# A change to a kernel

A Trainium2 kernel in raw Bass. Each change is traced through the code before it is run; then its result is given, and at the end why.

## The inputs

From the reference program:

~~~python
kernel_name = 'mk_seq_preln_d1_jaxref_r2_d8caa2'
_drawn_inputs = setup_inputs
def setup_inputs(seed: int=0):
    np.random.seed(seed)
    _w = jnp.asarray
    def _L0_attn_setup():
        import jax, jax.numpy as jnp
        import numpy as np
        EMBED_DIM = 512
        NUM_HEADS = 16
        HEAD_DIM = EMBED_DIM // NUM_HEADS
        FEATURE_EPS = 1e-06
        DEN_EPS = 1e-06
        key = jax.random.key(seed)
        k_x, k_qw, k_qb, k_ow, k_ob = jax.random.split(key, 5)
        b, l = (2, 1024)
        x = jax.random.normal(k_x, (b, l, EMBED_DIM), dtype=jnp.float32)
        s = 1.0 / np.sqrt(EMBED_DIM)
        qkv_w = jax.random.uniform(k_qw, (3 * EMBED_DIM, EMBED_DIM), minval=-s, maxval=s, dtype=jnp.float32)
        qkv_b = jax.random.uniform(k_qb, (3 * EMBED_DIM,), minval=-s, maxval=s, dtype=jnp.float32)
        out_w = jax.random.uniform(k_ow, (EMBED_DIM, EMBED_DIM), minval=-s, maxval=s, dtype=jnp.float32)
        out_b = jax.random.uniform(k_ob, (EMBED_DIM,), minval=-s, maxval=s, dtype=jnp.float32)
        return {'x': x, 'qkv_w': qkv_w, 'qkv_b': qkv_b, 'out_w': out_w, 'out_b': out_b}
    _L0_attn_in = _L0_attn_setup()
    def _L0_ffn_setup():
        import jax, jax.numpy as jnp
        import numpy as np
        EPS = 1e-05
        key = jax.random.key(seed)
        kx, kw, kb = jax.random.split(key, 3)
        B, S, K, N = (8, 4096, 512, 512)
        x = jax.random.normal(kx, (B, S, K), dtype=jnp.float32)
        W = jax.random.normal(kw, (N, K), dtype=jnp.float32) * 0.02
        weight_scale = jnp.maximum(jnp.max(jnp.abs(W), axis=1, keepdims=True) / 127.0, EPS)
        weight_int8 = jnp.clip(jnp.round(W / weight_scale), -128, 127).astype(jnp.int8)
        bias = jax.random.normal(kb, (N,), dtype=jnp.float32) * 0.01
        return {'x': x, 'weight_int8': weight_int8, 'weight_scale': weight_scale, 'bias': bias}
    _L0_ffn_in = _L0_ffn_setup()
    _d = {'L0_attn_x': _L0_attn_in['x'], 'L0_attn_qkv_w': _L0_attn_in['qkv_w'], 'L0_attn_qkv_b': _L0_attn_in['qkv_b'], 'L0_attn_out_w': _L0_attn_in['out_w'], 'L0_attn_out_b': _L0_attn_in['out_b'], 'L0_ffn_weight_int8': _L0_ffn_in['weight_int8'], 'L0_ffn_weight_scale': _L0_ffn_in['weight_scale'], 'L0_ffn_bias': _L0_ffn_in['bias']}
    _x0 = _d['L0_attn_x']
    _d['L0_attn_x'] = jax.random.normal(jax.random.fold_in(jax.random.key(seed), 1), (8, 1024, 512), dtype=_x0.dtype)
    del _x0
    return _d
def setup_inputs(seed=0):
    import zlib
    import numpy as np
    out = dict(_drawn_inputs(seed))
    spreads = {}
    factors = {'L0_attn_qkv_b': 3.677, 'L0_ffn_bias': 6.282}
    for name, (base, spread) in spreads.items():
        noise = np.random.default_rng([zlib.crc32(name.encode()), seed]).standard_normal(out[name].shape)
        drawn = base * np.exp(spread * noise) if base else spread * noise
        out[name] = jnp.asarray(drawn.astype(out[name].dtype))
    for name, factor in factors.items():
        out[name] = (out[name] * factor).astype(out[name].dtype)
    return out
~~~

## The kernel

This version passes the check below. Parts that the changes do not touch are left out, as marked.

~~~python
from contextlib import ExitStack
import numpy as np
import concourse.bass as bass
from concourse import mybir
ALU = mybir.AluOpType
ACT = mybir.ActivationFunctionType
AX = mybir.AxisListType
F32 = mybir.dt.float32
F32R = mybir.dt.float32r
BF16 = mybir.dt.bfloat16
F16 = mybir.dt.float16
I8 = mybir.dt.int8
I32 = mybir.dt.int32
P = 128
LN_EPS = 1e-05
FEATURE_EPS = 1e-06
DEN_EPS = 1e-06
# ... lines 18 to 23 left out
def build(nc, x, qkv_wt, qkv_b, qk_b, out_wt, out_b, ffn_wt, ffn_scale, ffn_bias, out):
    B, L, E = x.shape
    HEADS = 16
    D = E // HEADS
    EC = E // P
    CHUNK = P
    CB = L // CHUNK
    GROUP = 2
    GT = GROUP * CHUNK
    N = B * CB
    HG = HEADS // 4
    QK = 2 * HG
    VW = D + 1
# ... lines 37 to 51 stand in the diff
    x_t = x.rearrange("b (c p) e -> (b c) p e", p=P)
    out_t = out.rearrange("b (c p) e -> (b c) p e", p=P)
    x1_spill = nc.dram_tensor("x1_spill", (N, P, E), F32, kind="Internal").ap()
    def tile_of(dram, n):
        return dram[n] if isinstance(n, int) else dram[bass.ds(n, 1)].rearrange("a p e -> (a p) e")
    with ExitStack() as top:
        def sem(name):
            return top.enter_context(nc.semaphore(name))
        def buf(stack, name, shape, dt=F32):
            return stack.enter_context(nc.sbuf_tensor(name, shape, dt))
        ident = buf(top, "ident", [P, P])
# ... lines 63 to 68 left out
        RING = 2 * CB
        x1_ring = buf(top, "x1_ring", [P, RING, E])
# ... lines 71 to 75 left out
        pool_consts = sem("pool_consts")
# ... lines 77 to 88 left out
        qk_hi_done = sem("qk_hi_done")
        qk_lo_done = sem("qk_lo_done")
        stacked = [sem("keys_stacked"), sem("queries_stacked")]
# ... lines 92 to 96 left out
        xn_ready = sem("xn_ready")
        xb_ready = sem("xb_ready")
        xt_ready = sem("xt_ready")
        xt_hi_done = sem("xt_hi_done")
# ... lines 101 to 107 stand in the diff
        sc_copied = sem("sc_copied")
        sc_low = sem("sc_low")
# ... lines 110 to 113 left out
        squares_ready = [sem("squares_ready"), sem("last_squares_ready")]
        sums_ready = sem("sums_ready")
# ... lines 116 to 129 stand in the diff
        op_ready = sem("op_ready")
        x1_ready = sem("x1_ready")
# ... lines 132 to 134 left out
        def upto(b, c, per=1, k=None):
            return (b * CB + c) * per + (per if k is None else k)
        def upto_inner(b, c, per=1, k=None):
            return (b * (CB - 1) + c) * per + (per if k is None else k)
# ... lines 139 to 143 left out
        with ExitStack() as one:
# ... lines 145 to 157 left out
            t1 = buf(one, "t1", [P, GROUP])
            t2 = buf(one, "t2", [P, GROUP])
# ... lines 160 to 180 stand in the diff
            ones_bf = buf(one, "ones_bf", [P, P], BF16)
            sums = buf(one, "sums", [P, 4])
            bounds = buf(one, "bounds", [P, 4])
            largest = buf(one, "largest", [P, 3])
            powers = buf(one, "powers", [P, 3])
            inverse = buf(one, "inverse", [P, 3])
            qk_scale = buf(one, "qk_scale", [P, 2])
            w_scale = buf(one, "w_scale", [P, 3])
            wo_bound = buf(one, "wo_bound", [P, 1])
            wo_power = buf(one, "wo_power", [P, 1])
            wo_inverse = buf(one, "wo_inverse", [P, 1])
# ... lines 192 to 204 stand in the diff
            at_hi = buf(one, "at_hi", [P, EC, P], F16)
            at_lo = buf(one, "at_lo", [P, EC, P], F16)
            stats2 = buf(one, "stats2", [P, 6])
            recent_stats = buf(one, "recent_stats", [P, CB, 4])
            def bank(name, shape):
                return one.enter_context(nc.psum_tensor(name, shape, F32))
            unit = bank("unit", [P, 2, 512])
            sc = bank("sc", [P, 2, HG, CHUNK])
            o = bank("o", [P, 2, 512])
            st = bank("st", [P, 512])
            misc = bank("misc", [P, 512])
            UNITS = [[("xt", 0)] + [("qk", i) for i in range(2, QK)],
                     [("xt", 1), ("v", 0), ("v", 1), ("qk", 0), ("qk", 1)]]
            order = UNITS[0] + UNITS[1]
            unit_bank = {u: n % 2 for n, u in enumerate(order)}
            assert len(order) % 2 == 0
            def projections_of(c, last):
                units = [(c // GROUP + (2 if u in UNITS[1] and u[0] == "qk" else 1), u) for u in UNITS[c % GROUP][1:]]
# ... lines 223 to 226 left out
            def _(sp):
                def load_x(c):
                    sp.dma_start(xs[:, c, :], x_t[c]).then_inc(x_loaded[c], 16)
                load_x(0)
                load_x(1)
                for i in range(EC):
                    sp.dma_start(stage[:, i, :], qkv_wt[i * P:(i + 1) * P, :]).then_inc(w_loaded[i], 16)
                sp.dma_start(wo_stage, out_wt.rearrange("(c p) n -> p c n", p=P)).then_inc(wo_loaded, 16)
                for c in range(2, CB):
                    load_x(c)
                def store_x1(b, c):
# ... lines 238 to 258 stand in the diff
                            for t in range(RING):
                                sp.dma_start(x1[t], x1_spill[t]).then_inc(x1_loaded[t], 16)
                def move_x(b, c, first, last):
# ... lines 262 to 267 left out
                    sp.wait_ge(x1_stored[p], (b if c == 0 else b + 1) * 16)
                    sp.wait_ge(x1_read, upto(b, c - 1))
                    sp.dma_start(xs[:, p, :], tile_of(x_t, b * CB + (c - 1 + CB))).then_inc(x_loaded[p], 16)
                batches(sp, body)
                for c in range(CB):
                    sp.wait_ge(x1_stored[c], 16 * (B - 1))
# ... lines 274 to 283 stand in the diff
                    pool.wait_ge(xn_ready, upto(b, c))
                    pool.tensor_tensor(xs[:, c % CB, :], xs[:, c % CB, :], o_bias[:, :], ALU.add).then_inc(xb_ready, 1)
                pool.wait_ge(consts_loaded[3], 16)
                pool.tensor_tensor(bias_squares, bias_row, bias_row, ALU.mult).then_inc(bias_squared, 1)
# ... lines 288 to 304 stand in the diff
                    split_values(0, j)
                def body(b, first, last):
                    for c in range(CB):
                        for r in range(4):
                            pool.wait_ge(sc_low, upto(b, c, 4, r + 1))
                            pool.nop(nofuse=True)
                            for am in (am_hi, am_lo):
                                ins = pool.affine_select(out=am[:, r, :, :], in_=am[:, r, :, :], compare_op=ALU.is_ge,
                                                         fill=0.0, base=0, pattern=[[0, HG], [1, CHUNK]],
                                                         channel_multiplier=-1)
                            ins.then_inc(masked, 1)
                        if not (last and c >= CB - AHEAD):
# ... lines 317 to 325 stand in the diff
            @block.tensor
            def _(pe):
                last_user = [None, None]
                def take_bank(b, kind, c, i):
                    n = unit_bank[(kind, c % GROUP if kind == "xt" else i)]
# ... lines 331 to 340 left out
                def transpose_x(b, c):
                    dst = take_bank(b, "xt", c, 0)
                    pe.wait_ge(xn_ready, upto(b, c))
                    for i in range(EC):
                        mm = pe.transpose(dst[:, i * P:(i + 1) * P], xn[:, c % GROUP, i * P:(i + 1) * P], ident[:, :])
                    mm.then_inc(xt_ready, 1)
                def project_qk(b, g, i):
# ... lines 348 to 351 left out
                    terms = [(k, wp, xp) for k in range(EC) for wp, xp in ((w_hi, xt_hi), (w_hi, xt_lo), (w_lo, xt_hi))]
                    for n, (k, wp, xp) in enumerate(terms):
                        mm = pe.matmul(dst[:, 0:GT], wp[:, k, f:f + P], xp[:, g % 2, k, :],
                                       start=(n == 0), stop=(n == len(terms) - 1))
                    mm.then_inc(qk_ready, 1)
                def project_v(b, g, j):
                    dst = take_bank(b, "v", GROUP * g + j, j)
                    terms = [(k, wp, xp) for k in range(EC) for wp, xp in ((w_hi, xt_hi), (w_lo, xt_hi), (w_hi, xt_lo))]
                    for n, (k, wp, xp) in enumerate(terms):
                        mm = pe.matmul(dst, xp[:, g % 2, k, j * P:(j + 1) * P], wp[:, k, 2 * E:3 * E],
# ... lines 362 to 365 left out
                def place(c):
                    return (c // GROUP) % 2, slice(c % GROUP * P, (c % GROUP + 1) * P)
                def scores(b, c, r, first):
                    par, at = place(c)
                    if r == 0:
                        n = b * (CB // GROUP) + c // GROUP + 1
                        pe.wait_ge(stacked[0], n * STACK_DMAS * 16)
                        pe.wait_ge(stacked[1], n * STACK_DMAS * 16)
                    if not (first and c == 0 and r < 2):
                        pe.wait_ge(sc_low, upto(b, c, 4, r - 1))
                    for g in range(HG):
                        h = r * HG + g
                        mm = pe.matmul(sc[:, r % 2, g, :], stack[0:3 * D, par, 0, h, at], stack[0:3 * D, par, 1, h, at],
                                       start=True, stop=True)
# ... lines 380 to 387 stand in the diff
                    mm.then_inc(at_ready, 1)
                def project_out(b, c):
                    pe.wait_ge(at_lo_done, upto(b, c))
                    terms = [(k, wp, xp) for k in range(EC) for wp, xp in ((wo_hi, at_hi), (wo_lo, at_hi), (wo_hi, at_lo))]
# ... lines 392 to 404 stand in the diff
                        pe.wait_ge(attn_ready, upto(b, c - 1, 2, half + 1))
                    if half == 0:
                        pe.wait_ge(v_lo_done, upto(b, c))
# ... lines 408 to 420 stand in the diff
                            mm = pe.matmul(o[:, half, n * VW:(n + 1) * VW], am[:, h % 4, h // 4, :],
                                           vp[:, par, c % GROUP, h, :], start=clear,
                                           stop=(n == HB - 1 and am is am_lo), skip_group_check=True)
                            clear = False
# ... lines 425 to 441 stand in the diff
                for i in range(EC + 1):
# ... lines 443 to 445 left out
                    term = squares[:, (i - 1) % 2, :] if i > 0 else bias_squares
                    for n, dst in enumerate(sum_banks):
                        mm = pe.matmul(dst, ones_bf[0:rows, :], term[0:rows, n * E:(n + 1) * E],
# ... lines 449 to 451 left out
                for k in range(EC):
                    mm = pe.matmul(misc[:, :], ones_bf[:, :], wo_squares[:, k, :], start=(k == 0), stop=(k == EC - 1))
# ... lines 454 to 466 left out
                def body(b, first, last):
# ... lines 468 to 470 left out
                    for c in range(CB):
# ... lines 472 to 486 left out
                            projections(1)
# ... lines 488 to 495 stand in the diff
                        outputs(b, c, 1, first)
# ... lines 497 to 505 left out
            def _(act):
# ... lines 507 to 515 left out
                def split_x(b, c):
                    act.wait_ge(xt_ready, upto(b, c))
                    act.activation(xt_hi[:, (c // GROUP) % 2, :, c % GROUP * P:(c % GROUP + 1) * P],
                                   unit[:, unit_bank[("xt", c % GROUP)], :].rearrange("p (c n) -> p c n", c=EC),
                                   ACT.Copy).then_inc(xt_hi_done, 1)
# ... lines 521 to 537 stand in the diff
                                   ACT.Copy).then_inc(v_hi_done, 1)
                def copy_scores(b, c, r, first):
                    if r == 0 and not (first and c == 0):
# ... lines 541 to 546 stand in the diff
                                   ACT.Copy).then_inc(at_hi_done, 1)
# ... lines 548 to 560 left out
                for n in (1, 0, 2):
                    act.activation(w_hi[:, :, n * E:(n + 1) * E], stage[:, :, n * E:(n + 1) * E], ACT.Copy,
                                   scale=w_scale[:, n:n + 1]).then_inc(w_hi_done, 1)
# ... lines 564 to 574 left out
                split_qk(0, 0, range(4, QK))
# ... lines 576 to 578 left out
                act.activation(wo_hi[:, :, :], wo_stage, ACT.Copy, scale=wo_scale[:, 0:1]).then_inc(wo_hi_done, 1)
                for j in range(GROUP):
                    split_values(0, j)
# ... lines 582 to 588 stand in the diff
                        if not (last and c >= CB - AHEAD):
                            split_x(b, c + AHEAD)
                        more = not (last and c // GROUP + 1 >= CB // GROUP)
                        todo = [(g, u[1]) for g, u in projections_of(c, last) if u[0] == "qk"]
# ... lines 593 to 611 left out
                            ln_root(b, c // GROUP + 3)
# ... lines 613 to 626 stand in the diff
                            act.wait_ge(consts_loaded[6], 16)
                            act.activation(ffn_w[:, :, :], ffn_i8.bitcast(I8), ACT.Copy).then_inc(ffn_w_ready, 1)
# ... lines 629 to 631 left out
            def _(dve):
# ... lines 633 to 662 left out
                def split_x(b, c):
                    par, at = (c // GROUP) % 2, slice(c % GROUP * P, (c % GROUP + 1) * P)
                    dve.wait_ge(xt_hi_done, upto(b, c))
                    dve.tensor_tensor(xt_lo[:, par, :, at], unit[:, unit_bank[("xt", c % GROUP)], :].rearrange("p (c n) -> p c n", c=EC),
                                      xt_hi[:, par, :, at], ALU.subtract).then_inc(xt_lo_done, 1)
                def finish_values(b, g, i):
                    dve.wait_ge(v_ready, upto(b, GROUP * g + i))
                    dve.tensor_tensor(v1[:, g % 2, i, :, 0:D],
                                      unit[:, unit_bank[("v", i)], :].rearrange("p (h d) -> p h d", h=HEADS),
                                      v_bias_scaled[:, :].rearrange("p (h d) -> p h d", h=HEADS), ALU.add).then_inc(v_done, 1)
# ... lines 673 to 684 stand in the diff
                                             in1=am_hi[:, r, :, :], op0=ALU.mult, op1=ALU.subtract).then_inc(sc_low, 1)
                def split_attn(b, c):
                    dve.wait_ge(at_hi_done, upto(b, c))
                    dve.tensor_tensor(at_lo[:, :, :], misc[:, :].rearrange("p (c n) -> p c n", c=EC),
                                      at_hi[:, :, :], ALU.subtract).then_inc(at_lo_done, 1)
# ... lines 690 to 702 left out
                def keep_stats(b):
                    dve.wait_ge(x1_read, upto(b, CB - 1))
                    dst = all_stats[:, b] if isinstance(b, int) else all_stats[:, bass.ds(b, 1)].rearrange("p a c s -> p (a c) s")
                    dve.tensor_copy(dst, recent_stats[:, :, :]).then_inc(batch_stats, 1)
# ... lines 707 to 713 stand in the diff
                def normalise(b, c, half, first):
                    if half == 0 and not (first and c == 0):
                        dve.wait_ge(at_ready, upto(b, c - 1))
                    dve.wait_ge(rden_ready, upto(b, c, 2, half + 1))
                    dve.tensor_tensor(attn[:, half * HB:(half + 1) * HB, :],
                                      o[:, half, 0:HB * VW].rearrange("p (h w) -> p h w", w=VW)[:, :, 0:D],
                                      rden[:, half, :].unsqueeze(2).to_broadcast([P, HB, D]), ALU.mult).then_inc(attn_ready, 1)
# ... lines 721 to 735 stand in the diff
                    split_x(0, c)
                dve.wait_ge(w_loaded[EC - 1], 16)
                dve.wait_ge(sums_ready, EC - 1)
                dve.tensor_tensor(squares[:, (EC - 1) % 2, :], stage[:, EC - 1, :], stage[:, EC - 1, :], ALU.mult
# ... lines 740 to 744 left out
                def step(ins):
                    n[0] += 1
                    ins.then_inc(power_step, 1)
                    dve.wait_ge(power_step, n[0])
                dve.wait_ge(bounds_ready, 1)
                step(dve.tensor_scalar(largest[:, 0:2], bounds[:, 0:2], FEATURE_EPS, None, ALU.add))
# ... lines 751 to 757 stand in the diff
                for k, at in enumerate((slice(0, HG), slice(HG, QK))):
                    step(dve.tensor_scalar(qk_bias_scaled[:, at], qk_bias[:, at], qk_scale[:, k:k + 1], None, ALU.mult))
                assert n[0] == FEATURE_STEPS
                for i, k in enumerate((1, 0, 2)):
                    dve.wait_ge(w_hi_done, i + 1)
                    dve.scalar_tensor_tensor(out=w_lo[:, :, k * E:(k + 1) * E], in0=stage[:, :, k * E:(k + 1) * E],
# ... lines 764 to 773 stand in the diff
                dve.wait_ge(wo_sums_ready, 1)
                dve.tensor_reduce(sums[:, 3:4], misc[:, :], AX.X, ALU.max).then_inc(wo_sums_read, 1)
                m = [0]
                def out_of(ins):
                    m[0] += 1
                    ins.then_inc(out_step, 1)
                    dve.wait_ge(out_step, m[0])
                dve.wait_ge(wo_bound_ready, 1)
                out_of(dve.tensor_scalar(wo_bound[:, :], wo_bound[:, :], SMALLEST, None, ALU.max))
                out_of(dve.tensor_scalar(wo_power[:, :].bitcast(I32), wo_bound[:, :].bitcast(I32), EXPONENT_BITS, None, ALU.bitwise_and))
# ... lines 784 to 797 stand in the diff
                dve.scalar_tensor_tensor(out=wo_lo[:, :, :], in0=wo_stage, scalar=wo_scale[:, 0:1], in1=wo_hi[:, :, :],
                                         op0=ALU.mult, op1=ALU.subtract).then_inc(wo_lo_done, 1)
                ln_moments(0, 2, True)
                ln_normalise(0, 2)
                def body(b, first, last):
                    for c in range(CB):
# ... lines 804 to 842 left out
                        if c < CB - 1:
# ... lines 844 to 849 stand in the diff
                residual(B - 1, CB - 1)
                x1_moments(B - 1, CB - 1)
                keep_stats(B - 1)
        with ExitStack() as two:
            ROUNDS = N // RING
            DEEP = 4
# ... lines 856 to 889 left out
            tp = [two.enter_context(nc.psum_tensor(f"tp{i}", [P, EC, P], F32)) for i in range(DEEP)]
# ... lines 891 to 938 left out
            def _(pool):
                pool.memset(one_row[:, :], 0.0).then_inc(one_row_ready, 1)
                pool.wait_ge(one_row_ready, 1)
                for r in range(3):
                    at = (0, 2 * P // 4, 3 * P // 4)[r]
# ... lines 944 to 958 left out
            def _(pe):
                def transpose(i, t, first):
                    pe.wait_ge(u_ready, seen(i, t))
                    if not (first and t < DEEP):
                        pe.wait_ge(xq_t_ready, seen(i, t - DEEP))
                    for k in range(EC):
                        mm = pe.transpose(tp[t % DEEP][:, k, :], u[:, t % DEEP, k * P:(k + 1) * P], ident[:, :])
                    mm.then_inc(tp_ready, 1)
# ... lines 967 to 1017 left out
                def step(ins):
                    n[0] += 1
                    ins.then_inc(step2, 1)
# ... lines 1021 to 1094 left out
def kernel(L0_attn_x, L0_attn_qkv_w, L0_attn_qkv_b, L0_attn_out_w, L0_attn_out_b, L0_ffn_weight_int8,
# ... lines 1096 to 1099 left out
    E = L0_attn_x.shape[-1]
# ... lines 1101 to 1112 left out
    ins = [nc.dram_tensor(name, a.shape, mybir.dt.from_np(a.dtype), kind="ExternalInput").ap() for name, a in arrays.items()]
# ... lines 1114 to 1117 left out
~~~

## The check

Each version is built for the chip and then run in the instruction-level simulator with its race detector on. The run must end, and the outputs must be finite and agree with the reference within bounds. A version can fail by a data race, a semaphore race, a deadlock, NaN or inf, wrong values, a read of memory that it has not written, or a refusal by the build. The simulator fills memory that was never written with NaN and refuses most reads of bytes that still belong to an earlier tile.

## Change 1, to the kernel above

~~~diff
--- before.py
+++ after.py
@@ -37,15 +37,19 @@
     HB = HEADS // 2
     AHEAD = 2 * GROUP
     STACK_DMAS = 3 * 4
+    KEY_DMAS = 2 * GROUP * HG
     LN_STEPS = 5
-    WEIGHT_STEPS = 5
-    FEATURE_STEPS = 8
+    WEIGHT_STEPS = 6
+    FEATURE_STEPS = 9
     POWER_STEPS = 14
     OUT_STEPS = 6
     X_TOP = 2.0 ** 4
     W_TOP = 2.0 ** 10
     QK_TOP = X_TOP * W_TOP
-    V_TOP = X_TOP * W_TOP
+    WV_TOP = 2.0 ** 5
+    V_TOP = X_TOP * WV_TOP
+    V_ONE = 2.0 ** 9
+    AT_TOP = 2.0 ** 14
     OUT_TOP = 2.0 ** 10
     SCORE_TOP = 2.0 ** 13
     SCORE_FACTOR = SCORE_TOP / (D * QK_TOP ** 2)
@@ -101,7 +105,6 @@
         xt_lo_done = sem("xt_lo_done")
         qk_ready = sem("qk_ready")
         qk_done = sem("qk_done")
-        q_eps_done = sem("q_eps_done")
         v_ready = sem("v_ready")
         v_done = sem("v_done")
         sc_ready = sem("sc_ready")
@@ -116,14 +119,15 @@
         sums_read = sem("sums_read")
         bounds_ready = sem("bounds_ready")
         power_step = sem("power_step")
-        kn_ready = sem("kn_ready")
-        kn_copied = sem("kn_copied")
+        keys_turned = sem("keys_turned")
         o_ready = sem("o_ready")
         den_ready = sem("den_ready")
         rden_ready = sem("rden_ready")
         attn_ready = sem("attn_ready")
         st_ready = sem("st_ready")
-        s_updated = sem("s_updated")
+        s_added = sem("s_added")
+        s_hi_done = sem("s_hi_done")
+        s_lo_done = sem("s_lo_done")
         at_ready = sem("at_ready")
         at_hi_done = sem("at_hi_done")
         at_lo_done = sem("at_lo_done")
@@ -160,21 +164,23 @@
             rstd = buf(one, "rstd", [P, GROUP])
             xt_hi = buf(one, "xt_hi", [P, 2, EC, GT], F16)
             xt_lo = buf(one, "xt_lo", [P, 2, EC, GT], F16)
-            q_t = buf(one, "q_t", [P, 2, HG, GT])
-            k_t = buf(one, "k_t", [P, 2, HG, GT])
+            f_t = buf(one, "f_t", [P, QK, GT])
             v1 = buf(one, "v1", [P, 2, GROUP, HEADS, VW])
             v_hi = buf(one, "v_hi", [P, 2, GROUP, HEADS, VW], F16)
             v_lo = buf(one, "v_lo", [P, 2, GROUP, HEADS, VW], F16)
             am_hi = buf(one, "am_hi", [P, 4, HG, CHUNK], F16)
             am_lo = buf(one, "am_lo", [P, 4, HG, CHUNK], F16)
-            qk_hi = buf(one, "qk_hi", [P, QK, GT], F16)
-            qk_lo = buf(one, "qk_lo", [P, QK, GT], F16)
+            qk_hi = buf(one, "qk_hi", [P, 2, QK, GT], F16)
+            qk_lo = buf(one, "qk_lo", [P, 2, QK, GT], F16)
+            kn_hi = buf(one, "kn_hi", [P, 2, GROUP, HG, P], F16)
+            kn_lo = buf(one, "kn_lo", [P, 2, GROUP, HG, P], F16)
             stack = buf(one, "stack", [P, 2, 2, HEADS, GT], F16)
             slab = stack[:, :, :, :, :].rearrange("p b a h t -> p (b a h t)")
             stage = slab.bitcast(F32)[:, 0:3 * EC * E].rearrange("p (c n) -> p c n", c=EC)
             wo_stage = slab.bitcast(F32)[:, 3 * EC * E:4 * EC * E].rearrange("p (c n) -> p c n", c=EC)
-            squares = q_t[:, :, :, :].rearrange("p a g t -> p (a g t)").bitcast(BF16)[:, 0:6 * E].rearrange("p (a n) -> p a n", a=2)
-            bias_row = k_t[:, :, :, :].rearrange("p a g t -> p (a g t)")[0:1, 0:3 * E]
+            spare = x1_ring[:, :, :].rearrange("p t e -> p (t e)")
+            squares = spare[:, 0:3 * E].bitcast(BF16).rearrange("p (a n) -> p a n", a=2)
+            bias_row = spare[0:1, 4 * E:7 * E]
             bias_squares = am_hi[:, :, :, :].rearrange("p a g t -> p (a g t)").bitcast(BF16)[0:1, 0:3 * E]
             wo_squares = am_lo[:, :, :, :].rearrange("p a g t -> p (a g t)").bitcast(BF16).rearrange("p (c n) -> p c n", c=EC)
             ffn_i8 = slab.bitcast(I32)[:, 0:E].rearrange("p (c n) -> p c n", c=EC)
@@ -192,13 +198,13 @@
             wo_scale = buf(one, "wo_scale", [P, 1])
             out_unscale = buf(one, "out_unscale", [P, 1])
             eps_scaled = buf(one, "eps_scaled", [P, 2])
-            kn_eps = buf(one, "kn_eps", [P, 1])
             a_scale = buf(one, "a_scale", [P, 1])
             v_scale = buf(one, "v_scale", [P, 1])
             den_eps = buf(one, "den_eps", [P, 1])
             v_bias_scaled = buf(one, "v_bias_scaled", [P, E])
-            kn = buf(one, "kn", [P, HG, P])
             state = buf(one, "state", [P, HG, 4, VW])
+            s_hi = buf(one, "s_hi", [P, HG, 4, VW], F16)
+            s_lo = buf(one, "s_lo", [P, HG, 4, VW], F16)
             den = buf(one, "den", [P, 2, HB])
             rden = buf(one, "rden", [P, 2, HB])
             attn = buf(one, "attn", [P, HEADS, D])
@@ -238,21 +244,34 @@
                     sp.wait_ge(x1_ready, upto(b, c))
                     sp.dma_start(tile_of(x1_spill, b * CB + c), xs[:, c % CB, :]).then_inc(x1_stored[c % CB], 16)
                 def stack_parts(b, g, kq):
-                    units = slice(kq * HG, (kq + 1) * HG)
+                    units, par = slice(kq * HG, (kq + 1) * HG), g % 2
                     for s, part in (((0, qk_hi), (1, qk_hi), (2, qk_lo)), ((0, qk_hi), (2, qk_hi), (1, qk_lo)))[kq]:
                         sp.wait_ge(qk_hi_done if part is qk_hi else qk_lo_done,
                                    upto(b, GROUP * g, QK // GROUP, (kq + 1) * HG))
                         for r in range(4):
                             sp.dma_start(stack[s * D:(s + 1) * D, g % 2, kq, r * HG:(r + 1) * HG, :],
-                                         part[r * D:(r + 1) * D, units, :]).then_inc(stacked[kq], 16)
+                                         part[r * D:(r + 1) * D, par, units, :]).then_inc(stacked[kq], 16)
+                def turn_keys(b, g, first):
+                    if not first:
+                        sp.wait_ge(st_ready, (b * (CB - 1) + (GROUP * (g - 1) if g > 0 else -1)) * 2)
+                    for part, done, turned in ((qk_hi, qk_hi_done, kn_hi), (qk_lo, qk_lo_done, kn_lo)):
+                        sp.wait_ge(done, upto(b, GROUP * g, QK // GROUP, HG))
+                        sp.nop(nofuse=True)
+                        for j in range(GROUP):
+                            for i in range(HG):
+                                sp.dma_start_transpose(turned[:, g % 2, j, i, :], part[:, g % 2, i, j * P:(j + 1) * P]
+                                                       ).then_inc(keys_turned, 16)
                 sp.wait_ge(w_lo_done, 3)
                 stack_parts(0, 0, 0)
+                turn_keys(0, 0, True)
                 stack_parts(0, 0, 1)
                 sp.wait_ge(wo_lo_done, 1)
                 def body(b, first, last):
                     for c in range(CB):
                         if not (last and c // GROUP + 1 >= CB // GROUP):
                             stack_parts(b, c // GROUP + 1, c % GROUP)
+                            if c % GROUP == 0:
+                                turn_keys(b, c // GROUP + 1, first and c == 0)
                         move_x(b, c, first, last)
                         if last and c == CB - 2:
                             sp.wait_ge(v_ready, N)
@@ -274,10 +293,11 @@
             @block.gpsimd
             def _(pool):
                 pool.memset(ident[:, :], 0.0).then_inc(pool_consts, 1)
-                pool.memset(state[:, :, :, :], 0.0).then_inc(pool_consts, 1)
-                pool.memset(v1[:, :, :, :, :], 1.0).then_inc(pool_consts, 1)
+                pool.memset(s_hi[:, :, :, :], 0.0).then_inc(pool_consts, 1)
+                pool.memset(s_lo[:, :, :, :], 0.0).then_inc(pool_consts, 1)
+                pool.memset(v1[:, :, :, :, :], V_ONE).then_inc(pool_consts, 1)
                 pool.memset(ones_bf[:, :], 1.0).then_inc(pool_consts, 1)
-                pool.wait_ge(pool_consts, 4)
+                pool.wait_ge(pool_consts, 5)
                 pool.affine_select(out=ident[:, :], in_=ident[:, :], compare_op=ALU.not_equal, fill=1.0,
                                    base=0, pattern=[[-1, P]], channel_multiplier=1).then_inc(pool_consts, 1)
                 def add_bias(b, c):
@@ -288,17 +308,10 @@
                 pool.wait_ge(consts_loaded[2], 16)
                 for c in range(GROUP):
                     add_bias(0, c)
-                def add_eps(b, g):
-                    for i in range(HG):
-                        pool.wait_ge(qk_done, upto(b, GROUP * g, QK // GROUP, HG + i + 1))
-                        pool.nop(nofuse=True)
-                        pool.tensor_scalar(q_t[:, g % 2, i, :], q_t[:, g % 2, i, :], eps_scaled[:, 0:1], None, ALU.add
-                                           ).then_inc(q_eps_done, 1)
                 def split_values(b, c):
                     at = (slice(None), (c // GROUP) % 2, c % GROUP)
                     pool.wait_ge(v_hi_done, upto(b, c))
                     pool.tensor_tensor(v_lo[at], v1[at], v_hi[at], ALU.subtract).then_inc(v_lo_done, 1)
-                add_eps(0, 0)
                 for c in range(GROUP, AHEAD):
                     add_bias(0, c)
                 for j in range(GROUP):
@@ -317,9 +330,7 @@
                             add_bias(b, c + AHEAD)
                         g = c // GROUP + 1
                         if not (last and g >= CB // GROUP):
-                            if c % GROUP == 0:
-                                add_eps(b, g)
-                            else:
+                            if c % GROUP == 1:
                                 for j in range(GROUP):
                                     split_values(b, GROUP * g + j)
                 batches(pool, body)
@@ -380,8 +391,8 @@
                     mm.then_inc(sc_ready, 1)
                 def transpose_attn(b, c):
                     pe.wait_ge(attn_ready, upto(b, c, 2))
-                    if c % CB < CB - 1:
-                        pe.wait_ge(kn_copied, upto_inner(b, c))
+                    if not (isinstance(b, int) and b * CB + c == 0):
+                        pe.wait_ge(x1_ready, upto(b, c - 1))
                     for i in range(EC):
                         mm = pe.transpose(misc[:, i * P:(i + 1) * P],
                                           attn[:, 4 * i:4 * i + 4, :].rearrange("p h d -> p (h d)"), ident[:, :])
@@ -392,13 +403,6 @@
                     for n, (k, wp, xp) in enumerate(terms):
                         mm = pe.matmul(misc[:, :], xp[:, k, :], wp[:, k, :], start=(n == 0), stop=(n == len(terms) - 1))
                     mm.then_inc(op_ready, 1)
-                def transpose_keys(b, c, first):
-                    par, at = place(c)
-                    if not (first and c == 0):
-                        pe.wait_ge(x1_ready, upto(b, c - 1))
-                    for g in range(HG):
-                        mm = pe.transpose(misc[:, g * P:(g + 1) * P], k_t[:, par, g, at], ident[:, :])
-                    mm.then_inc(kn_ready, 1)
                 def outputs(b, c, half, first):
                     par, at = place(c)
                     if not (first and c == 0):
@@ -408,13 +412,14 @@
                         pe.wait_ge(masked, upto(b, c, 4))
                     clear = True
                     if c > 0:
-                        pe.wait_ge(s_updated, upto_inner(b, c - 1, 2, half + 1))
+                        pe.wait_ge(s_lo_done, upto_inner(b, c - 1))
                         for i in range(2):
                             g = 2 * half + i
-                            pe.matmul(o[:, half, i * 4 * VW:(i + 1) * 4 * VW], q_t[:, par, g, at],
-                                      state[:, g, :, :].rearrange("p h w -> p (h w)"),
-                                      start=clear, stop=False, skip_group_check=True)
-                            clear = False
+                            for qp, sp_ in ((qk_hi, s_hi), (qk_hi, s_lo), (qk_lo, s_hi)):
+                                pe.matmul(o[:, half, i * 4 * VW:(i + 1) * 4 * VW], qp[:, par, HG + g, at],
+                                          sp_[:, g, :, :].rearrange("p h w -> p (h w)"),
+                                          start=clear, stop=False, skip_group_check=True)
+                                clear = False
                     for n in range(HB):
                         h = half * HB + n
                         for am, vp in ((am_hi, v_hi), (am_hi, v_lo), (am_lo, v_hi)):
@@ -425,17 +430,19 @@
                     mm.then_inc(o_ready, 1)
                 def keys_values(b, c, half, first):
                     par, _at = place(c)
-                    if half == 0:
-                        pe.wait_ge(kn_copied, upto_inner(b, c))
+                    if half == 0 and c % GROUP == 0:
+                        pe.wait_ge(keys_turned, (b * (CB // GROUP) + c // GROUP + 1) * KEY_DMAS * 16)
                     if not (first and c == 0 and half == 0):
-                        pe.wait_ge(s_updated, upto_inner(b, c, 2, half))
+                        pe.wait_ge(s_added, upto_inner(b, c, 2, half))
+                    terms = ((kn_hi, v_hi), (kn_hi, v_lo), (kn_lo, v_hi))
                     for i in range(2):
                         g = 2 * half + i
-                        mm = pe.matmul(st[:, i * 4 * VW:(i + 1) * 4 * VW], kn[:, g, :],
-                                       v1[:, par, c % GROUP, 4 * g:4 * g + 4, :].rearrange("p h w -> p (h w)"),
-                                       start=True, stop=True)
+                        for n, (kp, vp) in enumerate(terms):
+                            mm = pe.matmul(st[:, i * 4 * VW:(i + 1) * 4 * VW], kp[:, par, c % GROUP, g, :],
+                                           vp[:, par, c % GROUP, 4 * g:4 * g + 4, :].rearrange("p h w -> p (h w)"),
+                                           start=(i == 0 and n == 0), stop=(i == 1 and n == len(terms) - 1), skip_group_check=True)
                     mm.then_inc(st_ready, 1)
-                pe.wait_ge(pool_consts, 5)
+                pe.wait_ge(pool_consts, 6)
                 for c in range(GROUP):
                     transpose_x(0, c)
                 pe.wait_ge(bias_squared, 1)
@@ -488,8 +495,6 @@
                         if not (first and c == 0):
                             project_out(b, c - 1)
                         projections(1)
-                        if c < CB - 1:
-                            transpose_keys(b, c, first)
                         outputs(b, c, 0, first)
                         if c % GROUP == 0:
                             projections(1)
@@ -521,17 +526,15 @@
                 def features(b, g, i):
                     f = (i + HG) % QK
                     act.wait_ge(qk_ready, upto(b, GROUP * g, QK // GROUP, i + 1))
-                    act.activation((k_t if i < HG else q_t)[:, g % 2, i % HG, :], unit[:, unit_bank[("qk", i)], 0:GT], ACT.Relu,
+                    if not (isinstance(b, int) and b * CB + GROUP * g == 0):
+                        act.wait_ge(qk_lo_done, upto(b, GROUP * (g - 1), QK // GROUP, i + 1))
+                    act.activation(f_t[:, i, :], unit[:, unit_bank[("qk", i)], 0:GT], ACT.Relu,
                                    bias=qk_bias_scaled[:, f:f + 1]).then_inc(qk_done, 1)
                 def split_qk(b, g, units):
                     for i in units:
-                        if i < HG:
-                            act.wait_ge(qk_done, upto(b, GROUP * g, QK // GROUP, i + 1))
-                            act.activation(qk_hi[:, i, :], k_t[:, g % 2, i, :], ACT.Identity, bias=eps_scaled[:, 1:2]
-                                           ).then_inc(qk_hi_done, 1)
-                        else:
-                            act.wait_ge(q_eps_done, upto(b, GROUP * g, HG // GROUP, i - HG + 1))
-                            act.activation(qk_hi[:, i, :], q_t[:, g % 2, i - HG, :], ACT.Copy).then_inc(qk_hi_done, 1)
+                        act.wait_ge(qk_done, upto(b, GROUP * g, QK // GROUP, i + 1))
+                        act.activation(qk_hi[:, g % 2, i, :], f_t[:, i, :], ACT.Identity, bias=eps_scaled[:, 1 - i // HG:2 - i // HG]
+                                       ).then_inc(qk_hi_done, 1)
                 def split_values(b, c):
                     act.wait_ge(v_done, upto(b, c))
                     act.activation(v_hi[:, (c // GROUP) % 2, c % GROUP, :, :], v1[:, (c // GROUP) % 2, c % GROUP, :, :],
@@ -541,6 +544,14 @@
                         act.wait_ge(o_ready, upto(b, c - 1, 2))
                     act.wait_ge(sc_ready, upto(b, c, 4, r + 1))
                     act.activation(am_hi[:, r, :, :], sc[:, r % 2, :, :], ACT.Copy, scale=SCORE_FACTOR).then_inc(sc_copied, 1)
+                def split_state(b, c):
+                    act.wait_ge(s_added, upto_inner(b, c, 2))
+                    if c > 0:
+                        act.wait_ge(s_lo_done, upto_inner(b, c - 1))
+                    for r in range(4):
+                        own = (slice(D * r, D * (r + 1)), slice(None), r, slice(None))
+                        ins = act.activation(s_hi[own], state[own], ACT.Copy)
+                    ins.then_inc(s_hi_done, 1)
                 def split_attn(b, c):
                     act.wait_ge(at_ready, upto(b, c))
                     act.activation(at_hi[:, :, :], misc[:, :].rearrange("p (c n) -> p c n", c=EC),
@@ -582,7 +593,7 @@
                 for i in range(2):
                     features(0, 1, i)
                 ln_root(0, 2)
-                act.wait_ge(pool_consts, 5)
+                act.wait_ge(pool_consts, 6)
                 act.activation(ident_bf[:, :], ident[:, :], ACT.Copy).then_inc(ffn_w_ready, 1)
                 def body(b, first, last):
                     for c in range(CB):
@@ -613,14 +624,12 @@
                         if more and c % GROUP == 1:
                             for j in range(GROUP):
                                 split_values(b, c + 1 + j)
-                        if c < CB - 1:
-                            act.wait_ge(kn_ready, upto_inner(b, c))
-                            act.activation(kn[:, :, :], misc[:, :].rearrange("p (g n) -> p g n", g=HG),
-                                           ACT.Identity, bias=kn_eps[:, 0:1], scale=SCORE_FACTOR).then_inc(kn_copied, 1)
                         next_features(1)
                         next_features(len(todo))
                         if more and c % GROUP == 0:
                             split_qk(b, c // GROUP + 1, (4, 5))
+                        if c < CB - 1:
+                            split_state(b, c)
                         if last and c == CB - 2:
                             act.dma_start(ffn_i8, ffn_wt.rearrange("(c p) n -> p c n", p=P)).then_inc(consts_loaded[6], 16)
                         if last and c == CB - 1:
@@ -673,12 +682,9 @@
                 def split_qk(b, g, units):
                     for i in units:
                         dve.wait_ge(qk_hi_done, upto(b, GROUP * g, QK // GROUP, i + 1))
-                        if i < HG:
-                            dve.scalar_tensor_tensor(out=qk_lo[:, i, :], in0=k_t[:, g % 2, i, :], scalar=eps_scaled[:, 1:2],
-                                                     in1=qk_hi[:, i, :], op0=ALU.add, op1=ALU.subtract).then_inc(qk_lo_done, 1)
-                        else:
-                            dve.tensor_tensor(qk_lo[:, i, :], q_t[:, g % 2, i - HG, :], qk_hi[:, i, :], ALU.subtract
-                                              ).then_inc(qk_lo_done, 1)
+                        dve.scalar_tensor_tensor(out=qk_lo[:, g % 2, i, :], in0=f_t[:, i, :],
+                                                 scalar=eps_scaled[:, 1 - i // HG:2 - i // HG], in1=qk_hi[:, g % 2, i, :],
+                                                 op0=ALU.add, op1=ALU.subtract).then_inc(qk_lo_done, 1)
                 def split_scores(b, c, r):
                     dve.wait_ge(sc_copied, upto(b, c, 4, r + 1))
                     dve.scalar_tensor_tensor(out=am_lo[:, r, :, :], in0=sc[:, r % 2, :, :], scalar=SCORE_FACTOR,
@@ -707,7 +713,7 @@
                 def den_max(b, c, half):
                     dve.wait_ge(o_ready, upto(b, c, 2, half + 1))
                     dve.tensor_scalar(den[:, half, :], o[:, half, 0:HB * VW].rearrange("p (h w) -> p h w", w=VW)[:, :, D],
-                                      den_eps[:, 0:1], None, ALU.max).then_inc(den_ready, 1)
+                                      den_eps[:, 0:1], 1.0 / AT_TOP, ALU.max, ALU.mult).then_inc(den_ready, 1)
                 def den_reciprocal(b, c, half):
                     dve.wait_ge(den_ready, upto(b, c, 2, half + 1))
                     dve.reciprocal(rden[:, half, :], den[:, half, :]).then_inc(rden_ready, 1)
@@ -721,15 +727,23 @@
                 def add_to_state(b, c, half):
                     dve.wait_ge(st_ready, upto_inner(b, c, 2, half + 1))
                     if c > 0:
-                        dve.wait_ge(s_updated, upto_inner(b, c - 1, 2, half + 1))
+                        dve.wait_ge(s_added, upto_inner(b, c - 1, 2, half + 1))
+                        dve.wait_ge(s_lo_done, upto_inner(b, c - 1))
+                    own = state[:, 2 * half:2 * half + 2, :, :].rearrange("p g h w -> p (g h w)")
+                    new = st[:, 0:8 * VW]
+                    if c == 0:
+                        if not (isinstance(b, int) and b == 0):
+                            dve.wait_ge(s_lo_done, upto_inner(b - 1, CB - 2))
+                        ins = dve.tensor_scalar(own, new, SCORE_FACTOR, None, ALU.mult)
+                    else:
+                        ins = dve.scalar_tensor_tensor(out=own, in0=new, scalar=SCORE_FACTOR, in1=own, op0=ALU.mult, op1=ALU.add)
+                    ins.then_inc(s_added, 1)
+                def split_state(b, c):
+                    dve.wait_ge(s_hi_done, upto_inner(b, c))
                     for r in range(4):
-                        own = state[D * r:D * (r + 1), 2 * half:2 * half + 2, r, :]
-                        new = st[D * r:D * (r + 1), 0:8 * VW].rearrange("p (g h w) -> p g h w", g=2, h=4)[:, :, r, :]
-                        if c == 0:
-                            ins = dve.tensor_copy(own, new)
-                        else:
-                            ins = dve.tensor_tensor(own, new, own, ALU.add)
-                    ins.then_inc(s_updated, 1)
+                        own = (slice(D * r, D * (r + 1)), slice(None), r, slice(None))
+                        ins = dve.tensor_tensor(s_lo[own], state[own], s_hi[own], ALU.subtract)
+                    ins.then_inc(s_lo_done, 1)
                 ln_moments(0, 0, True)
                 ln_normalise(0, 0)
                 for c in range(GROUP):
@@ -751,7 +765,8 @@
                 step(dve.tensor_scalar(largest[:, 2:3], bounds[:, 2:3], SMALLEST, None, ALU.max))
                 step(dve.tensor_scalar(powers[:, :].bitcast(I32), largest[:, :].bitcast(I32), EXPONENT_BITS, None, ALU.bitwise_and))
                 step(dve.reciprocal(inverse[:, :], powers[:, :]))
-                step(dve.tensor_scalar(w_scale[:, :], inverse[:, :], W_TOP, None, ALU.mult))
+                step(dve.tensor_scalar(w_scale[:, 0:2], inverse[:, 0:2], W_TOP, None, ALU.mult))
+                step(dve.tensor_scalar(w_scale[:, 2:3], inverse[:, 2:3], WV_TOP, None, ALU.mult))
                 assert n[0] == WEIGHT_STEPS
                 step(dve.tensor_scalar(qk_scale[:, :], inverse[:, 0:2], QK_TOP, None, ALU.mult))
                 dve.wait_ge(consts_loaded[0], 16)
@@ -764,10 +779,9 @@
                                              scalar=w_scale[:, k:k + 1], in1=w_hi[:, :, k * E:(k + 1) * E],
                                              op0=ALU.mult, op1=ALU.subtract).then_inc(w_lo_done, 1)
                 step(dve.tensor_scalar(eps_scaled[:, :], qk_scale[:, :], FEATURE_EPS, None, ALU.mult))
-                step(dve.tensor_scalar(kn_eps[:, :], eps_scaled[:, 1:2], SCORE_FACTOR, None, ALU.mult))
                 step(dve.tensor_scalar(v_scale[:, :], inverse[:, 2:3], V_TOP, None, ALU.mult))
                 step(dve.tensor_scalar(a_scale[:, :], inverse[:, 0:1], inverse[:, 1:2], SCORE_TOP / D, ALU.mult, ALU.mult))
-                step(dve.tensor_scalar(den_eps[:, :], a_scale[:, :], DEN_EPS, None, ALU.mult))
+                step(dve.tensor_scalar(den_eps[:, :], a_scale[:, :], DEN_EPS * V_ONE, None, ALU.mult))
                 dve.wait_ge(consts_loaded[1], 16)
                 step(dve.tensor_scalar(v_bias_scaled[:, :], v_bias[:, :], v_scale[:, 0:1], None, ALU.mult))
                 assert n[0] == POWER_STEPS
@@ -784,14 +798,14 @@
                 out_of(dve.reciprocal(wo_inverse[:, :], wo_power[:, :]))
                 out_of(dve.tensor_scalar(wo_scale[:, :], wo_inverse[:, :], OUT_TOP, None, ALU.mult))
                 out_of(dve.tensor_scalar(out_unscale[:, :], wo_power[:, :], 1.0 / OUT_TOP, None, ALU.mult))
-                out_of(dve.tensor_scalar(out_unscale[:, :], powers[:, 2:3], out_unscale[:, 0:1], 1.0 / V_TOP, ALU.mult, ALU.mult))
+                out_of(dve.tensor_scalar(out_unscale[:, :], powers[:, 2:3], out_unscale[:, 0:1], V_ONE / (V_TOP * AT_TOP), ALU.mult, ALU.mult))
                 assert m[0] == OUT_STEPS
                 ln_moments(0, 1, True)
                 ln_normalise(0, 1)
                 split_qk(0, 0, range(QK))
                 for c in range(GROUP, AHEAD):
                     split_x(0, c)
-                dve.wait_ge(pool_consts, 5)
+                dve.wait_ge(pool_consts, 6)
                 for j in range(GROUP):
                     finish_values(0, 0, j)
                 dve.wait_ge(wo_hi_done, 1)
@@ -844,6 +858,8 @@
                             add_to_state(b, c, 1)
                         if more and c % GROUP == 0:
                             split_qk(b, g, (4, 5))
+                        if c < CB - 1:
+                            split_state(b, c)
                 batches(dve, body)
                 split_attn(B - 1, CB - 1)
                 x1_moments(B - 1, CB - 2)
~~~

### Trace

1. Hunks in order.
   - Constants: KEY_DMAS = 2·2·4 = 16, WEIGHT_STEPS 6, FEATURE_STEPS 9, and the WV_TOP, V_ONE and AT_TOP scales.
   - Semaphores: q_eps_done, kn_ready, kn_copied and s_updated go. keys_turned, s_added, s_hi_done and s_lo_done come.
   - Buffers: q_t and k_t become f_t. qk_hi/qk_lo gain parity. kn_hi/kn_lo and s_hi/s_lo are new. squares and bias_row move to x1_ring. kn and kn_eps go.
   - SP: parity in stack_parts, new turn_keys. Pool: new memsets, add_eps gone.
   - PE: transpose_keys gone, three-term state and key products, changed waits.
   - ACT: features, split_qk and new split_state. DVE: split_qk, den_max, add_to_state, split_state, scale steps.

2. Step counts. `largest` twice, powers, reciprocal and two w_scale steps make 6. With qk_scale and two bias steps it is 9. With eps, v_scale, a_scale, den_eps and v_bias_scaled it is 14 = POWER_STEPS. The out steps stay at 6. Pool makes five memset increments and waits for 5, then affine_select gives the sixth. PE, ACT and DVE wait for 6. Counts agree.

3. Scales. v carries V_TOP = 2^9 and its ones column V_ONE = 2^9. SCORE_FACTOR = 2^13/(2^5·2^28) = 2^-20. Even 1024 keys of 2^15 against ones of 2^9 give 2^34·2^-20 = 2^14, inside fp16. den is divided by AT_TOP, so attn holds the factor AT_TOP·V_TOP/V_ONE, and out_unscale carries V_ONE/(V_TOP·AT_TOP). den_eps has V_ONE. The algebra closes.

4. Could the off-diagonal part of state leak into the output? s_hi and s_lo are written only at `(slice(D * r, D * (r + 1)), slice(None), r, slice(None))`; Pool zeroes the rest before pool_consts 5. PE multiplies by s_hi/s_lo, not state. At c == 0 state is wholly overwritten, so it needs no memset. Closed.

5. st accumulation. The first matmul has start=True at i=0, n=0, clearing the bank's bits. At i=1 the columns 132 to 263 are clear, so the first write overwrites. The Trainium skill's PSUM page states exactly that rule. The output is 264 fp32 wide, inside one bank. Closed.

6. State hand-over. keys_values half 1 waits for half 0's s_added. ACT split_state waits `s_added, upto_inner(b, c, 2)`, then DVE waits s_hi_done, and outputs(c+1) waits `s_lo_done, upto_inner(b, c)`. Can s_hi(c) be overwritten while outputs(c) reads it? add_to_state(c, 1) needs keys_values(c, 1). The removed transpose_keys placed keys_values after its kn_copied, but the exact order against outputs(c, 1) is in left-out lines. Nothing printed shows a violation.

7. misc bank. transpose_keys held the x1_ready wait for the previous residual. transpose_attn now waits `x1_ready, upto(b, c - 1)` itself, except for global chunk 0. The removed wait was replaced.

8. f_t is single. features(g, i) waits qk_lo_done for (g-1, i). For b=0, g=1, i=0 the value is 1, given by DVE's startup split_qk. Both ACT's copy and DVE's subtraction have then read the slot. Closed.

9. x1_ring as scratch. bias_row spans floats 2048 to 3583 and squares 0 to 1535, so they are disjoint. The ring's printed x1 loads come near the last chunk, long after. Growth is 8 KiB (qk) + 8 KiB (kn_hi/lo) + 2 KiB (s_hi/lo) − 8 KiB − 2 KiB, about 8 KiB. The total cannot be formed from the printed lines.

10. The transposes. Each source is a [128, 128] fp16 slice in SBUF and each destination is SBUF, 2 bytes, 128 partitions. Only SP issues them, so there is a single transposing stream. Legal by the DMA page of the Trainium skill.

11. WAR on kn. Group g' writes parity g'%2 after st_ready reaches (7b + 2(g'-1))·2. For b=0, g'=2 that is 4, which covers chunks 0 and 1, the readers of group 0. For g'=4 it is 12, covering chunks 0 to 5. For b=1, g'=1 it is 14, all of batch 0. Buffer reuse closes.

12. Does each keys_turned wait identify its own DMAs? One group adds 16·16 = 256. PE waits 256 for group 0, 512 for group 1, 768 for group 2. Group 1's DMAs are issued in SP's chunk 0, while PE's wait for 256 sits in keys_values(0, 0, 0). Old keys_values had to follow transpose_keys on PE, so it stands after that place. By then the projections in the chunk have taken units 2 and 3 of group 1; units 0 and 1 were projected at startup. Hence qk_ready for all four key units precedes PE's wait.

13. Can ACT and DVE finish those splits before PE passes the wait? features waits for qk_ready and the previous group's qk_lo_done, and split_qk for qk_done. None names st_ready or keys_turned. ACT's dependence on st_ready comes through split_state(c), printed at the chunk's end after `split_qk(..., (4, 5))`. The exact place of units 2 and 3 in ACT's body is left out, but it precedes unit 4 because qk_hi_done is counted in order.

14. SP for group 1 therefore needs qk_hi_done 12 and qk_lo_done 12, and with first and c == 0 no st_ready wait. For group 2 it needs st_ready 4, which implies only that group 0's keys_turned wait passed. No wait in SP is on `keys_turned` itself. So the 256 increments of group 2 may arrive while one transpose of group 1 is outstanding, and both count towards PE's 512.

15. Does queue order save it? The Trainium skill says HWDGE completion is not FIFO per issuing engine, and that two DMAs in flight on one semaphore let a wait pass before the earlier data lands. The stacked semaphores differ: each group's wait is in scores at r == 0, whose place against the next projections is in left-out lines. For keys_turned, the printed lines put the wait after them.

16. Deadlock check. SP's st_ready target concerns chunks before the current group, whose PE work needs no later SP action shown. ACT's and DVE's split_state form a chain, not a cycle. No hang appears.

17. Weighing. Arithmetic, step counts and buffer reuse close. The fault found is the single cumulative keys_turned, whose groups overlap in flight with no order between the later increments and the earlier wait. An early read of kn would be its consequence, so the semaphore race should be reported first. Left-out placement of ACT's splits keeps some doubt.

Verdict before the run: it fails with a semaphore race (chance of passing: 36 in 100).

### Result

The version passed the check.

## Why change 1 passed

A near version failed with a data race:

~~~text
RaceCondition: Serialization hazard (Pool instruction with Q7 core 2 reading SBUF partitions 32-47 then Pool instruction with Q7 core 0 reading SBUF partitions 32-47): the earlier instruction is Pool instruction #27 and engine Pool is only synchronized with Pool instructions through #26 when the current instruction issues; two Q7 cores both reading, or both writing, the same 16 SBUF partitions at the same time can corrupt data and hang the Pool engine (seen on trn2 hardware). Make the Pool engine wait for the earlier instruction's completion before it issues the current one.
Earlier instruction:
[cut]
~~~

From that version to this one:

~~~diff
--- before.py
+++ after.py
@@ -313,10 +313,4 @@
                     pool.wait_ge(v_hi_done, upto(b, c))
                     pool.tensor_tensor(v_lo[at], v1[at], v_hi[at], ALU.subtract).then_inc(v_lo_done, 1)
-                def split_state(b, c):
-                    pool.wait_ge(s_hi_done, upto_inner(b, c))
-                    for r in range(4):
-                        own = (slice(D * r, D * (r + 1)), slice(None), r, slice(None))
-                        ins = pool.tensor_tensor(s_lo[own], state[own], s_hi[own], ALU.subtract)
-                    ins.then_inc(s_lo_done, 1)
                 for c in range(GROUP, AHEAD):
                     add_bias(0, c)
@@ -340,6 +334,4 @@
                                 for j in range(GROUP):
                                     split_values(b, GROUP * g + j)
-                        if c < CB - 1:
-                            split_state(b, c)
                 batches(pool, body)
             @block.tensor
@@ -747,4 +739,10 @@
                         ins = dve.scalar_tensor_tensor(out=own, in0=new, scalar=SCORE_FACTOR, in1=own, op0=ALU.mult, op1=ALU.add)
                     ins.then_inc(s_added, 1)
+                def split_state(b, c):
+                    dve.wait_ge(s_hi_done, upto_inner(b, c))
+                    for r in range(4):
+                        own = (slice(D * r, D * (r + 1)), slice(None), r, slice(None))
+                        ins = dve.tensor_tensor(s_lo[own], state[own], s_hi[own], ALU.subtract)
+                    ins.then_inc(s_lo_done, 1)
                 ln_moments(0, 0, True)
                 ln_normalise(0, 0)
@@ -861,4 +859,6 @@
                         if more and c % GROUP == 0:
                             split_qk(b, g, (4, 5))
+                        if c < CB - 1:
+                            split_state(b, c)
                 batches(dve, body)
                 split_attn(B - 1, CB - 1)
~~~

The riskiest choice is the engine that computes `s_lo`. The near version did it on Pool, with `own` starting at partition `D * r` (0, 32, 64, 96). The deciding rule comes from the message: Pool's Q7 cores count from the operand's start, and two cores may not both read, or both write, the same 16 partitions without a wait for completion. Core 2 on partitions 32-47 fits an instruction starting at 0 and wide enough to reach them; core 0 there fits the `r = 1` slice. The pair is likely an earlier full-width Pool instruction and that slice, since the names are cut.

The passing version issues `dve.tensor_tensor(s_lo[own], state[own], s_hi[own], ALU.subtract)`. The Vector engine has no such cores, and both inputs start in the same quadrant, so the Trainium skill's two-input quadrant hazard is absent too.

`dve.wait_ge(s_hi_done, upto_inner(b, c))` orders the read of `s_hi`. PE waits for `s_lo_done` before using either half, and `add_to_state` waits for it before altering `state`.

The run reported no fault on `keys_turned`. Whether the checker found an order or treats those transposes as ordered is not known, and chip behaviour was not run.

The trace in hindsight. Steps 14 and 15 went wrong as a forecast of the check. From `then_inc(keys_turned, 16)` and the lack of a printed SP wait for group 1, they assumed that group 2's increments could meet PE's 512. Step 13 had not established when ACT and DVE make group 2's keys ready, yet step 17 ranked this as the fault. The skill's warning about a shared DMA semaphore is real. The passing version still has that cumulative semaphore, and the pass does not settle it for a chip.

Step 15 also set `stacked` apart on an order it had not shown, though `stack_parts` uses the same cumulative form.

No step tested the 32-partition slices against their engine. Step 4 quoted `slice(D * r, D * (r + 1))` only for leakage. Reading `dve.tensor_tensor` with `state[own]` and `s_hi[own]` would have shown the same start for both inputs and no Q7 cores involved. The recounted steps, scales and 8 KiB growth hold.

To carry over. When a change adds compute on 32-partition slices, check which engine runs it: on Pool, check each start partition against its neighbours' core ranges and waits, and on the Vector engine check that two SBUF inputs start in one quadrant. Report a cumulative DMA semaphore as an open chip risk unless each increment that a wait does not count is shown to be ordered after that wait or after the increments that it counts.
